# A change to a kernel

A Trainium2 kernel in raw Bass. Each change is traced through the code before it is run; then its result is given, and at the end why.

## The inputs

From the reference program:

~~~python
kernel_name = 'mk_flamingo_gated_d4_seqx_r8_5ed4c8'
~~~

The reference program's inputs, by name, type and shape:

~~~text
x: float32 [16, 128, 256]
ctx_2048: float32 [16, 128, 256]
g_xattn: float32 [4]
g_ffn: float32 [4]
L0_xattn_time_decay: float32 [256]
L0_xattn_time_first: float32 [256]
L0_ffn_input2: float32 [256, 256]
L0_ffn_scale: float32 []
L0_ffn_scale1: float32 []
L1_xattn_Wh: float32 [2, 128, 128]
L1_xattn_wg_w: float32 [256, 256]
L1_xattn_wo_w: float32 [256, 256]
L1_xattn_gn_gamma: float32 [256]
L1_xattn_gn_beta: float32 [256]
L1_ffn_gate_w: float32 [256, 32]
L1_ffn_wg: float32 [32, 256, 96]
L1_ffn_wu: float32 [32, 256, 96]
L1_ffn_wd: float32 [32, 96, 256]
L1_ffn_sg: float32 [256, 192]
L1_ffn_su: float32 [256, 192]
L1_ffn_sd: float32 [192, 256]
L2_ffn_gate_w: float32 [704, 256]
L2_ffn_up_w: float32 [704, 256]
L2_ffn_down_w: float32 [256, 704]
L2_ffn_gate_s: float32 [704]
L2_ffn_up_s: float32 [704]
L2_ffn_down_s: float32 [256]
L3_ffn_gate_w: float32 [1024, 256]
L3_ffn_gate_b: float32 [1024]
L3_ffn_val_w: float32 [1024, 256]
L3_ffn_val_b: float32 [1024]
L3_ffn_out_w: float32 [256, 1024]
L3_ffn_out_b: float32 [256]
~~~

## The kernel

This version passes the check below. Parts that the changes do not touch are left out, as marked.

~~~python
from contextlib import ExitStack
import concourse.bass as bass
from concourse import mybir
B, T, C = 16, 128, 256
P = 128
CH = C // P
GB = 4
NG = B // GB
W = GB * T
EPS = 1e-5
GN_EPS = 1e-3
F32 = mybir.dt.float32
# ... lines 13 to 18 left out
class Steps:
    def __init__(self, eng, sem, base=0, guard=None):
        self.eng, self.sem, self.base, self.guard, self.n = eng, sem, base, guard, 0
# ... lines 22 to 44 left out
class Phase:
    def __init__(self, nc, ctx, name):
        self.nc, self.ctx, self.name = nc, ctx, name
        self.sems = []
        ctx.callback(self.clear)
    def clear(self):
        nums = sorted(self.sems)
# ... lines 52 to 57 left out
    def sem(self, name):
        s = self.ctx.enter_context(self.nc.semaphore(f"{self.name}_{name}"))
        self.sems.append(s.num)
        return s
    def sb(self, name, shape, dt=F32):
        return self.ctx.enter_context(self.nc.sbuf_tensor(f"{self.name}_{name}", shape, dt))
    def ps(self, name, shape, dt=F32):
        return self.ctx.enter_context(self.nc.psum_tensor(f"{self.name}_ps_{name}", shape, dt))
class Norm:
    GUESS = float(0x5F3759DF)
    def __init__(self, ph, stats, eps, scale=1.0):
        self.stats, self.eps, self.scale = stats, eps, scale
        self.mean = ph.sb("mean", [P, B])
        self.rstd = ph.sb("rstd", [P, B])
        self.t = ph.sb("norm_tmp", [P, 4, B])
        self.chain = ph.sem("norm_chain")
# ... lines 74 to 87 left out
        for _ in range(3):
# ... lines 89 to 101 left out
def load_phase(nc, ctx, a, g):
    ph = Phase(nc, ctx, "load")
    loaded = ph.sem("loaded")
# ... lines 105 to 108 left out
    with nc.Block() as block:
        @block.sync
        def _(sp):
            sp.dma_start(g.x[:], a["x"].rearrange("b t c -> t b c")).then_inc(loaded, 16)
            sp.dma_start(gates_in[:], a["gates"]).then_inc(loaded, 16)
            sp.dma_start(g.ident[:], a["ident"]).then_inc(loaded, 16)
            sp.wait_ge(loaded, 48)
        @block.scalar
        def _(act):
            act.wait_ge(loaded, 48)
            nc.scalar.activation(g.gates[:], gates_in[:], ACT.Tanh).then_inc(tanh_done, 1)
        @block.vector
        def _(dve):
            dve.wait_ge(loaded, 48)
            nc.vector.tensor_copy(g.ident_bf[:], g.ident[:]).then_inc(bf_done, 1)
            row_stats(nc, dve, g, stats)
def wkv_phase(nc, ctx, a, g):
    ph = Phase(nc, ctx, "wkv")
# ... lines 127 to 137 left out
    sb = ph.sb("sb", [P, 2, CH, W])
# ... lines 139 to 159 left out
    with nc.Block() as block:
        @block.sync
        def _(sp):
            sp.dma_start(decay_in[:], a["decay"]).then_inc(decay_loaded, 16)
            for k in range(2):
                sp.dma_start(v[:, k], v_dram[k]).then_inc(v_loaded[k], 16)
            with sp.Fori(1, NG // 2) as j:
                for k in range(2):
                    sp.wait_ge(x_done, (2 * j + k - 1) * GB)
                    sp.dma_start(v[:, k], v_dram[2 * j + k]).then_inc(v_loaded[k], 16)
        @block.scalar
        def _(act):
            act.wait_ge(decay_loaded, 16)
            nc.scalar.activation(ch[:, 0], decay_in[:, 0], ACT.Exp).then_inc(exp_td, 1)
            act.wait_ge(exp_td, 1)
            nc.scalar.activation(ch[:, 1], ch[:, 0], ACT.Exp, scale=-1.0).then_inc(exp_w, 1)
            act.wait_ge(ch_ready, 2)
            with act.Fori(0, NG // 2) as j:
                for k in range(2):
                    act.wait_ge(k_ready, 2 * j + k + 1)
                    for h in range(CH):
                        nc.scalar.activation(e1[:, k, h], psk[k][:, h], ACT.Exp, bias=ch[:, 3, h:h + 1])
                        ins = nc.scalar.activation(e2[:, k, h], psk[k][:, h], ACT.Exp, bias=ch[:, 4, h:h + 1])
                    ins.then_inc(e_ready, 1)
        @block.gpsimd
        def _(pool):
            with pool.Fori(0, NG // 2) as j:
                for k in range(2):
                    pool.wait_ge(e_ready, 2 * j + k + 1)
                    pool.wait_ge(v_loaded[k], 16 * j + 16)
                    nc.gpsimd.tensor_tensor(e1v[:, k], e1[:, k], v[:, k], ALU.mult)
                    nc.gpsimd.tensor_tensor(e2v[:, k], e2[:, k], v[:, k], ALU.mult).then_inc(ev_ready, 1)
        @block.vector
        def _(dve):
# ... lines 194 to 198 left out
            nc.vector.tensor_tensor(ch[:, 4], decay_in[:, 1], ch[:, 2], ALU.subtract).then_inc(ch_ready, 1)
# ... lines 200 to 230 left out
        def _(pe):
            with pe.Fori(0, NG // 2) as j:
                for k in range(2):
                    for i in range(GB):
                        pe.wait_ge(xn_ready, (2 * j + k) * GB + i + 1)
                        for h in range(CH):
                            ins = nc.tensor.transpose(psk[k][:, h, i * T:(i + 1) * T],
                                                      xn[:, k, i, h * P:(h + 1) * P], g.ident[:])
                    ins.then_inc(k_ready, 1)
                for k in range(2):
                    pe.wait_ge(y_ready, 2 * j + k + 1)
                    for i in range(GB):
                        for h in range(CH):
                            ins = nc.tensor.transpose(psy[k][:, i, h * P:(h + 1) * P],
                                                      y[:, k, h, i * T:(i + 1) * T], g.ident[:])
                    ins.then_inc(yt_ready, 1)
# ... lines 247 to 249 left out
def fp8_phase(nc, ctx, a, g):
    ph = Phase(nc, ctx, "fp8")
# ... lines 252 to 255 left out
    scales = ph.sb("scales", [P, 2])
# ... lines 257 to 279 left out
    with nc.Block() as block:
        @block.sync
        def _(sp):
            sp.dma_start(w_in[:], a["fp8_w"]).then_inc(w_loaded, 16)
            sp.dma_start(scales[:], a["fp8_scales"]).then_inc(w_loaded, 16)
        @block.vector
        def _(dve):
# ... lines 287 to 294 left out
            nc.vector.tensor_copy(inv[:], scales[:]).then_inc(w_ready, 1)
# ... lines 296 to 311 left out
        def _(act):
            with act.Fori(0, NG // 2) as j:
                for k in range(2):
                    act.wait_ge(qt_made, 2 * j + k + 1)
                    nc.scalar.copy(qt[:, k], psq[k][:]).then_inc(qt_ready, 1)
        @block.tensor
        def _(pe):
            pe.wait_ge(w_ready, 1)
            with pe.Fori(0, NG // 2) as j:
                for k in range(2):
                    pe.wait_ge(q_ready, 2 * j + k + 1)
                    for i in range(GB):
                        for h in range(CH):
                            ins = nc.tensor.transpose(psq[k][:, h, i * T:(i + 1) * T],
                                                      q[:, k, i, h * P:(h + 1) * P], g.ident_bf[:])
                    ins.then_inc(qt_made, 1)
                for k in range(2):
                    pe.wait_ge(qt_ready, 2 * j + k + 1)
                    for i in range(GB):
                        for h in range(CH):
                            ins = nc.tensor.matmul(psy[k][:, i], qt[:, k, h, i * T:(i + 1) * T], wq[:, h],
                                                   start=(h == 0), stop=(h == CH - 1))
                    ins.then_inc(y_ready, 1)
RH = 2
def retention_scores_phase(nc, ctx, a, g):
    ph = Phase(nc, ctx, "scores")
# ... lines 338 to 343 left out
    xt = ph.sb("xt", [P, CH, W])
# ... lines 345 to 354 left out
    xt_made = ph.sem("xt_made")
    xt_ready = ph.sem("xt_ready")
# ... lines 357 to 367 left out
    with nc.Block() as block:
        @block.sync
        def _(sp):
            sp.dma_start(wh[:], a["ret_wh"]).then_inc(w_loaded, 16)
            sp.dma_start(wg[:], a["ret_wg"]).then_inc(w_loaded, 16)
            sp.dma_start(mask[:], a["ret_mask"]).then_inc(w_loaded, 16)
            for k in range(2):
                sp.dma_start(ct[:, k], c_dram[k]).then_inc(c_loaded[k], 16)
            with sp.Fori(1, NG // 2) as j:
                for k in range(2):
                    sp.wait_ge(v_made, 2 * j + k - 1)
                    sp.dma_start(ct[:, k], c_dram[2 * j + k]).then_inc(c_loaded[k], 16)
        @block.vector
        def _(dve):
            norm.on_vector(nc, dve)
            with dve.Fori(0, NG) as n:
                for i in range(GB):
                    norm.apply(nc, xn[:, i], g.x, n * GB + i).then_inc(xn_ready, 1)
                dve.wait_ge(k_made, n + 1)
                nc.vector.tensor_copy(kt[:], ps_c[:]).then_inc(k_ready, 1)
                dve.wait_ge(v_made, n + 1)
                nc.vector.tensor_copy(g.v[:, bass.ds(n * GB, GB)].rearrange("p b c -> p (b c)"),
                                      ps_b[:].rearrange("p a b -> p (a b)")).then_inc(v_ready, 1)
            dve.wait_ge(s_made, NG)
            dve.wait_ge(w_loaded, 48)
            step = Steps(dve, chain)
            step(nc.vector.tensor_tensor(masked[:], ps_s[:], mask[:], ALU.mult))
            step(nc.vector.scalar_tensor_tensor(masked[:], masked[:], -1.0, masked[:], ALU.mult, ALU.max))
            step(nc.vector.tensor_scalar(g.at[:], masked[:], 1.0, None, ALU.max))
            dve.wait_ge(v_ready, NG)
        @block.scalar
        def _(act):
            with act.Fori(0, NG) as n:
                act.wait_ge(xt_made, n + 1)
                nc.scalar.copy(xt[:], ps_a[:]).then_inc(xt_ready, 1)
                act.wait_ge(q_made, n + 1)
                nc.scalar.copy(qt[:], ps_b[:]).then_inc(q_ready, 1)
                act.wait_ge(w_made, n + 1)
                nc.scalar.activation(g.w[:, bass.ds(n * GB, GB)].rearrange("p b c -> p (b c)"),
                                     ps_c[:].rearrange("p a b -> p (a b)"), ACT.Relu).then_inc(w_ready, 1)
            act.wait_ge(w_ready, NG)
        @block.tensor
        def _(pe):
            pe.wait_ge(w_loaded, 48)
            def group(j, k, first, last):
# ... lines 413 to 418 left out
                ins.then_inc(xt_made, 1)
# ... lines 420 to 425 left out
                pe.wait_ge(xt_ready, n + 1)
                if not (first is True):
                    pe.wait_ge(v_ready, n)
                for h in range(RH):
                    ins = nc.tensor.matmul(ps_b[:, h], wh[:, h], xt[:, h], start=True, stop=True)
# ... lines 431 to 433 left out
                for i in range(GB):
                    for h in range(CH):
                        ins = nc.tensor.matmul(wide[:, i * C:(i + 1) * C], xt[:, h, i * T:(i + 1) * T], wg[:, h],
# ... lines 437 to 455 left out
def retention_out_phase(nc, ctx, a, g):
    ph = Phase(nc, ctx, "ret")
# ... lines 458 to 463 left out
    yt = ph.sb("yt", [P, 2, CH, W])
    yn = ph.sb("yn", [P, 2, GB, C])
# ... lines 466 to 471 stand in the diff
    y_ready = ph.sem("y_ready")
    yt_made = ph.sem("yt_made")
# ... lines 474 to 480 left out
    with nc.Block() as block:
        @block.sync
        def _(sp):
# ... lines 484 to 489 stand in the diff
                for k in range(2):
                    act.wait_ge(o_made, 2 * j + k + 1)
                    dst = o[:, bass.ds((2 * j + k) * GB, GB)].rearrange("p b (h c) -> p h b c", h=RH)
                    nc.scalar.copy(dst, pso[k][:]).then_inc(o_ready, 1)
            with act.Fori(0, NG // 2) as j:
                for k in range(2):
                    act.wait_ge(yt_made, 2 * j + k + 1)
                    nc.scalar.copy(yt[:, k], pso[k][:].rearrange("p h b c -> p h (b c)")).then_inc(yt_ready, 1)
        @block.vector
        def _(dve):
            with dve.Fori(0, NG) as n:
# ... lines 501 to 506 left out
            with dve.Fori(0, NG // 2) as j:
                step = Steps(dve, chain, per * j)
                for k in range(2):
# ... lines 510 to 514 left out
                    nc.vector.tensor_tensor(yn[:, k], yn[:, k], g.w[:, bass.ds(n * GB, GB)], ALU.mult).then_inc(
                        y_ready, 1)
                for k in range(2):
                    n = 2 * j + k
                    dve.wait_ge(z_ready, n + 1)
                    for i in range(GB):
                        b = n * GB + i
                        step(nc.vector.scalar_tensor_tensor(g.x[:, b], psz[k][:, i], g.gates[:, 1:2], g.x[:, b],
# ... lines 523 to 526 left out
        def _(pe):
            for n in range(NG):
# ... lines 529 to 534 left out
            pe.wait_ge(o_ready, NG)
            pe.wait_ge(w_loaded, 48)
            with pe.Fori(0, NG // 2) as j:
# ... lines 538 to 552 left out
def retention_phase(nc, ctx, a, g):
    ph = Phase(nc, ctx, "keep")
# ... lines 555 to 557 left out
    with ExitStack() as inner:
        retention_scores_phase(nc, inner, a, g)
    with ExitStack() as inner:
        retention_out_phase(nc, inner, a, g)
TOK = B * T
# ... lines 563 to 580 stand in the diff
        top = ph.sb("top", [P, GB, 8])
        total = ph.sb("total", [P, GB, 1])
        comb = ph.sb("comb", [P, GB, NE])
        comb_high = ph.sb("comb_high", [P, GB, NE], F32R)
        parts = ph.sb("parts", [P, 2, GB, CR])
        psl = [ph.ps(f"l{i}", [P, GB, NE]) for i in range(2)]
        psc = [ph.ps(f"c{i}", [P, W]) for i in range(2)]
# ... lines 588 to 593 left out
        comb_made = ph.sem("comb_made")
        comb_ready = ph.sem("comb_ready")
# ... lines 596 to 605 stand in the diff
            if router:
                nc.vector.memset(scores[:, :, :, NE:NE + PADS], -3.0).then_inc(pads_ready, 1)
# ... lines 608 to 610 left out
                nc.vector.memset(parts[:, :, :, CR - 1:CR], 0.0).then_inc(pads_ready, 1)
                dve.wait_ge(pads_ready, 4)
            with dve.Fori(0, NG // 2) as j:
# ... lines 614 to 620 stand in the diff
                        dve.wait_ge(scores_ready, 2 * j + k + 1)
                        for i in range(GB):
# ... lines 623 to 634 left out
                        step(nc.vector.tensor_tensor(comb[:], comb[:], total[:].to_broadcast([P, GB, NE]), ALU.mult))
                        step(nc.vector.tensor_copy(comb_high[:], comb[:]))
# ... lines 637 to 651 stand in the diff
                        act.wait_ge(pads_ready, 4)
                        nc.scalar.activation(scores[:, k, :, 0:NE], psl[k][:], ACT.Sigmoid).then_inc(scores_ready, 1)
                    for k in range(2):
                        n = 2 * j + k
                        act.wait_ge(comb_made, n + 1)
                        nc.scalar.copy(g.cbt[:, bass.ds(n * W, W)], psc[k][0:CR, :]).then_inc(comb_ready, 1)
            act.wait_ge(high_ready, NG)
            if router:
# ... lines 660 to 673 stand in the diff
                pe.wait_ge(w_loaded, 16)
            with pe.Fori(0, NG // 2) as j:
                for k in range(2):
                    for i in range(GB):
                        pe.wait_ge(xn_ready, (2 * j + k) * GB + i + 1)
                        for h in range(CH):
                            ins = nc.tensor.transpose(psx[k][:, h, i * T:(i + 1) * T],
                                                      xn[:, k, i, h * P:(h + 1) * P], g.ident[:])
                    ins.then_inc(xt_made, 1)
                if router:
                    for k in range(2):
                        pe.wait_ge(xt_ready, 2 * j + k + 1)
                        for i in range(GB):
                            for h in range(CH):
                                ins = nc.tensor.matmul(psl[k][:, i], xt[:, k, h, i * T:(i + 1) * T], gate_w[:, h],
                                                       start=(h == 0), stop=(h == CH - 1))
                        ins.then_inc(logits_ready, 1)
                    for k in range(2):
                        pe.wait_ge(parts_ready, 2 * j + k + 1)
# ... lines 693 to 707 stand in the diff
    hid_h = ph.sb("hid_h", [P, 2, W], F32R)
    hid_l = ph.sb("hid_l", [P, 2, W], F32R)
# ... lines 710 to 719 stand in the diff
    silu_ready = ph.sem("silu_ready")
    prod_ready = ph.sem("prod_ready")
# ... lines 722 to 724 left out
    down_done = ph.sem("down_done")
    x_done = ph.sem("x_done")
# ... lines 727 to 745 stand in the diff
    with nc.Block() as block:
# ... lines 747 to 764 stand in the diff
            into = (grp + 1) % 2
            return [x[:, t, cols] for x in (raw, high[into], low[into])], pieces[grp + 1] + (c - 1) * n + t
        def over_chunks(eng, grp, body, peel):
            if peel == 0:
                body(0)
            with eng.Fori(1 if peel == 0 else 0, CHUNKS if peel == 0 else CHUNKS - 1) as c:
                body(c)
            if peel:
# ... lines 773 to 781 stand in the diff
                        idx = counts[grp] + n * c + t
                        act.wait_ge(gu_made, idx + 1)
                        act.wait_ge(prod_ready, done(idx - 2))
                        u = starts[grp] + t
                        kw = {"scale": unit[:, 0, u:u + 1]} if scales else {}
                        nc.scalar.activation(silu[:, t % 2], psg[t % 2][:], ACT.Silu, **kw).then_inc(silu_ready, 1)
                        if grp + 1 < len(groups) and not isinstance(c, int) and t < groups[grp + 1]:
                            (src, dst, _), before = piece(grp, c, t)
                            act.wait_ge(loaded, 16 * (grp + 1))
                            act.wait_ge(down_done, done(counts[grp] - 1))
                            nc.scalar.copy(dst, src).then_inc(high_ready, 1)
                        act.wait_ge(hid_ready, done(idx))
                        act.wait_ge(down_done, done(idx - 2))
                        nc.scalar.copy(hid_h[:, t % 2], hid[:, t % 2]).then_inc(hid_h_ready, 1)
                over_chunks(act, grp, body, 0)
        @block.gpsimd
        def _(pool):
            for grp, n in enumerate(groups):
                def body(c):
                    for t in range(n):
                        idx = counts[grp] + n * c + t
                        pool.wait_ge(hid_h_ready, idx + 1)
                        nc.gpsimd.tensor_tensor(hid_l[:, t % 2], hid[:, t % 2], hid_h[:, t % 2],
                                                ALU.subtract).then_inc(hid_l_ready, 1)
                        if grp + 1 < len(groups) and not isinstance(c, int) and t < groups[grp + 1]:
                            (src, part, dst), before = piece(grp, c, t)
                            pool.wait_ge(high_ready, before + 1)
                            nc.gpsimd.tensor_tensor(dst, src, part, ALU.subtract).then_inc(low_ready, 1)
                over_chunks(pool, grp, body, 0)
        @block.vector
# ... lines 812 to 827 stand in the diff
                ys = psy[:].rearrange("p (b c) -> p b c", c=C)
                if scales:
                    wide = down[:].rearrange("p (o c) -> p o c", o=1).to_broadcast([P, GB, C])
                    nc.vector.tensor_tensor(scaled[:], ys, wide, ALU.mult).then_inc(chain, 1)
                    dve.wait_ge(chain, CHUNKS * grp + c + 1)
                    nc.vector.tensor_tensor(xs, scaled[:], xs, ALU.add).then_inc(x_done, 1)
                else:
                    nc.vector.scalar_tensor_tensor(xs, ys, g.gates[:, gate:gate + 1], xs, ALU.mult,
                                                   ALU.add).then_inc(x_done, 1)
                if grp == len(groups) - 1:
                    dve.wait_ge(x_done, AHEAD + CHUNKS * grp + c + 1)
                    for i in range(GB):
                        nc.vector.bn_stats(g.stats[:, c * GB + i], g.x[:, c * GB + i]).then_inc(stats_done, 1)
            for grp, n in enumerate(groups):
                def body(c):
                    for t in range(n):
# ... lines 844 to 846 left out
                        if combine:
# ... lines 848 to 852 left out
                        else:
                            u = starts[grp] + t
                            nc.vector.scalar_tensor_tensor(hid[:, t % 2], psu[t % 2][:], unit[:, 1, u:u + 1],
                                                           silu[:, t % 2], ALU.mult, ALU.mult).then_inc(hid_ready, 1)
                            nc.vector.engine_nop().then_inc(prod_ready, 1)
                        if t == 0:
                            if not isinstance(c, int):
                                residual(grp, c - 1)
                            elif grp:
                                residual(grp - 1, CHUNKS - 1)
                over_chunks(dve, grp, body, 0)
            residual(len(groups) - 1, CHUNKS - 1)
            dve.wait_ge(stats_done, B)
# ... lines 866 to 879 stand in the diff
                    m = 0
                    for h in range(CH):
                        at = slice(off + h * P, off + (h + 1) * P)
                        for wt, xt in ((wh, g.xh), (wl, g.xh), (wh, g.xl)):
                            ins = nc.tensor.matmul(dst[:], wt[:, t, at], xt[:, h, cols], start=(m == 0),
                                                   stop=(m == 3 * CH - 1))
                            m += 1
                if combine:
                    u = starts[grp] + t
                    ins = nc.tensor.matmul(psc[t % 2][:], sel[:, u * P:(u + 1) * P], g.cbt[:, cols], start=True,
                                           stop=True)
                ins.then_inc(gu_made, 1)
            def down_product(grp, c, t):
                n, wh, wl = groups[grp], high[grp % 2], low[grp % 2]
                idx = counts[grp] + n * c + t
                pe.wait_ge(hid_l_ready, done(idx))
                if t == 0:
                    pe.wait_ge(x_done, AHEAD + CHUNKS * grp + c)
# ... lines 898 to 906 left out
            for grp, n in enumerate(groups):
                def body(c):
                    for t in range(n):
# ... lines 910 to 913 left out
                        elif grp + 1 < len(groups):
                            up(grp + 1, 0, t + 2 - n)
                        down_product(grp, c, t)
                over_chunks(pe, grp, body, CHUNKS - 1)
def experts_phase(nc, ctx, a, g):
    ph = Phase(nc, ctx, "exp")
# ... lines 920 to 937 stand in the diff
NGRP = T // BLK
MAXROW = 3 * HT
# ... lines 940 to 943 left out
def channel_attention_phase(nc, ctx, a, g):
    ph = Phase(nc, ctx, "ca")
    norm = Norm(ph, g.stats, EPS)
    rstd_s = ph.sb("rstd_s", [P, B])
    sel_raw = ph.sb("sel_raw", [P, 2, NGRP, P])
    sel = ph.sb("sel", [P, 2, NGRP, P], F32R)
# ... lines 950 to 971 left out
    psq = ph.ps("q", [P, 2, 2 * C])
    psm = ph.ps("m", [P, 4 * C])
# ... lines 974 to 979 stand in the diff
    stats_done = ph.sem("stats_done")
    passed = ph.sem("passed")
# ... lines 982 to 998 left out
    high_ready = ph.sem("high_ready")
    low_ready = {True: ph.sem("low_by_vector"), False: ph.sem("low_by_pool")}
# ... lines 1001 to 1004 left out
    xt_made = ph.sem("xt_made")
# ... lines 1006 to 1010 left out
    def wait_low(eng, b, n):
        if n < 0:
            b, n = b - 1, n + NS
        if within(b):
            mine = n in ON_VECTOR
            same = [t for t in range(NS) if (t in ON_VECTOR) == mine]
            eng.wait_ge(low_ready[mine], len(same) * b + same.index(n) + 1)
    def take_low(eng, engine, b, n):
        mine = n in ON_VECTOR
        eng.wait_ge(high_ready, NS * b + n + 1)
        wait(eng, av_done, NS * b + n + 1 - BUFS)
        engine.tensor_tensor(prob_l[:, n % BUFS], prob[:, n % BUFS], prob_h[:, n % BUFS],
                             ALU.subtract).then_inc(low_ready[mine], 1)
    with nc.Block() as block:
        @block.sync
        def _(sp):
            sp.dma_start(sel_raw[:], a["ca_sel"]).then_inc(const_loaded, 16)
# ... lines 1028 to 1057 left out
                if within(b + 2):
                    block_k(1)
            body(-3, 1)
# ... lines 1061 to 1067 stand in the diff
            def body(b, k):
                for n in range(NS):
# ... lines 1070 to 1077 left out
                    if n == 1 and within(b + 2):
# ... lines 1079 to 1084 left out
                        nc.gpsimd.tensor_tensor(vparts[:, k, 1], vin[:, k], vparts[:, k, 0], ALU.subtract).then_inc(
# ... lines 1086 to 1096 left out
        def _(dve):
# ... lines 1098 to 1101 left out
            step(nc.vector.tensor_copy(sel[:], sel_raw[:]))
# ... lines 1103 to 1107 left out
            def body(b, k):
# ... lines 1109 to 1129 left out
                def make_q():
# ... lines 1131 to 1135 left out
                    nc.vector.tensor_tensor(ql[:], q[:], qh[:], ALU.subtract).then_inc(q_ready, 1)
# ... lines 1137 to 1145 left out
                def residual():
                    n = b - 2
                    dve.wait_ge(xt_made, b - 1)
# ... lines 1149 to 1177 left out
        def _(act):
            def body(b, k):
                def evacuate(pair):
# ... lines 1181 to 1183 left out
                    nc.scalar.copy(osb[:, 2 * pair:2 * pair + 2], pso[0:VC, 2 * pair:2 * pair + 2]).then_inc(
                        o_ready, 1)
                for n in range(NS):
# ... lines 1187 to 1194 left out
                    if within(b):
                        act.wait_ge(prob_ready, NS * b + n + 1)
                        wait(act, av_done, NS * b + n + 1 - BUFS)
                        nc.scalar.copy(prob_h[:, n % BUFS], prob[:, n % BUFS]).then_inc(high_ready, 1)
# ... lines 1199 to 1202 left out
        def _(pe):
            pe.wait_ge(const_ready, 1)
            def body(b, k):
# ... lines 1206 to 1272 left out
                def transpose_result():
# ... lines 1274 to 1277 left out
                    ins.then_inc(xt_made, 1)
# ... lines 1279 to 1308 left out
def causal_attention_phase(nc, ctx, a, g):
    ph = Phase(nc, ctx, "causal")
# ... lines 1311 to 1354 left out
    xt_made = ph.sem("xt_made")
# ... lines 1356 to 1358 left out
    with nc.Block() as block:
        @block.sync
        def _(sp):
            sp.dma_start(hmask[:], a["causal_hmask"]).then_inc(const_loaded, 16)
            sp.dma_start(tri_in[:], a["causal_tri"]).then_inc(const_loaded, 16)
            k_dram = a["ctx_t"].rearrange("h p (b t) -> b p h t", t=T)
            def body(b, k):
                wait(sp, kz_steps, HH * (b - 1))
                sp.sem_inc(passed, 1)
                wait(sp, vz_steps, CH * (b - 1))
                sp.sem_inc(passed, 1)
                sp.dma_start(kin[:, k], k_dram[b]).then_inc(kv_loaded[k], 16)
                sp.dma_start(vin[:, k], a["ctx"][b]).then_inc(kv_loaded[k], 16)
            pipeline(sp, 0, B - 1, B, 2, 0, body)
# ... lines 1373 to 1399 left out
        def _(dve):
# ... lines 1401 to 1405 left out
            def body(b, k):
                step = Steps(dve, chain, NDVE * (b + 2))
                other = (k + 1) % 2
                def shift(h):
# ... lines 1410 to 1414 left out
                    nc.vector.tensor_tensor(s[:, h], pss[h][:], mx[:, h].to_broadcast([P, HH, T]),
                                            ALU.subtract).then_inc(s_ready, 1)
# ... lines 1417 to 1422 left out
                if within(b + 2):
                    wait(dve, qt_made, b + 2)
                    nc.vector.tensor_scalar(q[:], g.x[:, b + 2], norm.mean[:, bass.ds(b + 2, 1)],
                                            rstd_s[:, bass.ds(b + 2, 1)], ALU.subtract, ALU.mult).then_inc(q_ready, 1)
                if within(b + 1):
                    shift(0)
                if within(b - 1):
# ... lines 1430 to 1432 left out
                    dve.wait_ge(xt_made, b)
# ... lines 1434 to 1447 left out
        def _(act):
            def body(b, k):
# ... lines 1450 to 1456 left out
                def transposed(u):
                    act.wait_ge(pt_made, NQ * b + u + 1)
                    wait(act, av_done, NQ * (b - 1) + u + 1)
                    nc.scalar.copy(pt[:, u * QH:(u + 1) * QH], psp[u % 2][:]).then_inc(pt_ready, 1)
                if within(b - 1):
                    act.wait_ge(av_done, NQ * b)
                    wait(act, xt_made, b - 1)
                    nc.scalar.copy(ot[:], pso[:]).then_inc(ot_ready, 1)
                for h in range(CH):
# ... lines 1466 to 1468 left out
                    if h == 1 and within(b + 2):
                        act.wait_ge(qt_made, b + 3)
                        nc.scalar.copy(qt[k][:], psq[:].rearrange("p (h t) -> p h t", t=T)).then_inc(qt_ready, 1)
# ... lines 1472 to 1475 left out
        def _(pe):
            pe.wait_ge(const_ready, 1)
            def body(b, k):
# ... lines 1479 to 1507 left out
                for u in range(NQ):
# ... lines 1509 to 1514 left out
                    if u == 1 and within(b - 1):
# ... lines 1516 to 1520 left out
                        ins.then_inc(xt_made, 1)
# ... lines 1522 to 1535 left out
def bit_phase(nc, ctx, a, g):
    ph = Phase(nc, ctx, "bit")
# ... lines 1538 to 1592 left out
    with nc.Block() as block:
        @block.sync
        def _(sp):
            for n in range(3):
                if n == 2:
                    sp.wait_ge(w_free, 1)
                sp.dma_start(w_in[n % 2][:], a[names[n]]).then_inc(w_loaded[n % 2], 16)
            for n, name in enumerate(("bit_gate_b", "bit_val_b")):
                sp.dma_start(bias[n][:], a[name]).then_inc(b_loaded, 16)
            sp.dma_start(out_bias[:], a["bit_out_b"]).then_inc(b_loaded, 16)
            with sp.Fori(0, B) as b:
                sp.wait_ge(x_ready, b + 1)
                sp.dma_start(g.out[b], g.x[:, b]).then_inc(stored, 16)
            sp.wait_ge(stored, 16 * B)
# ... lines 1607 to 1611 left out
        def _(dve):
# ... lines 1613 to 1615 left out
            for n in range(3):
# ... lines 1617 to 1624 left out
                nc.vector.tensor_scalar(wq[n][:], w[:], MAGIC_ROUND, None, ALU.subtract).then_inc(w_free, 1)
# ... lines 1626 to 1664 left out
        def _(act):
            def body(b, k):
# ... lines 1667 to 1674 left out
                if within(b - 1):
                    act.wait_ge(ht_made, b)
                    wait(act, y_made, b - 2)
                    nc.scalar.copy(qht[:, other], ps_t[:]).then_inc(ht_ready, 1)
                if within(b + 2):
                    act.wait_ge(qt_made, b + 3)
                    wait(act, gv_made, b + 1)
                    nc.scalar.copy(qxt[:, k], ps_q[:]).then_inc(qt_ready, 1)
            pipeline(act, -2, B, B, 3, 2, body)
        @block.gpsimd
        def _(pool):
            pool.wait_ge(b_loaded, 48)
            def body(b, k):
                pool.wait_ge(val_ready, b + 1)
                nc.gpsimd.tensor_tensor(val[:, k], val[:, k], bias[1][:], ALU.add).then_inc(biased, 1)
                pool.wait_ge(silu_ready, b + 1)
                pool.wait_ge(biased, b + 1)
                wait(pool, h_ready, b - 1)
                nc.gpsimd.tensor_tensor(hid[:, k], act_g[:, k], val[:, k], ALU.mult).then_inc(hid_ready, 1)
            pipeline(pool, 0, B - 1, B, 2, 0, body)
# ... lines 1695 to 1736 left out
def store_phase(nc, ctx, a, g):
    ph = Phase(nc, ctx, "store")
# ... lines 1739 to 1741 left out
        def _(sp):
            sp.dma_start(g.out.rearrange("b t c -> t b c"), g.x[:]).then_inc(stored, 16)
            sp.wait_ge(stored, 16)
class Shared:
# ... lines 1746 to 1750 left out
def program(nc, a, out, phases=None):
    g = Shared()
    g.out = out
    with ExitStack() as outer:
# ... lines 1755 to 1760 stand in the diff
        for phase in phases or PHASES:
            with ExitStack() as ctx:
                phase(nc, ctx, a, g)
def lay_out(x, ctx_2048, g_xattn, g_ffn, **w):
# ... lines 1765 to 1771 left out
    a["gates"] = rows(np.concatenate([g_xattn, g_ffn]))
# ... lines 1773 to 1789 left out
    d = d / np.sqrt(d.sum(-1))[:, None, :] / np.sqrt(C // RH)
    a["ret_mask"] = np.ascontiguousarray(d.transpose(2, 0, 1).astype(np.float32))
    def gated(gate, up, down, tiles):
        out = np.zeros((tiles, P, 3 * C), np.float32)
        for n, m in enumerate((gate, up)):
            wide = np.zeros((C, tiles * P), np.float32)
            wide[:, :m.shape[1]] = m
            out[:, :, n * C:(n + 1) * C] = wide.reshape(CH, P, tiles, P).transpose(2, 1, 0, 3).reshape(tiles, P, C)
        tall = np.zeros((tiles * P, C), np.float32)
        tall[:down.shape[0]] = down
        out[:, :, 2 * C:] = tall.reshape(tiles, P, C)
# ... lines 1801 to 1804 left out
    tiles = -(-units // P)
    a["moe_gate_w"] = contraction(w["L1_ffn_gate_w"])
    a["moe_w"] = gated(side_by_side(w["L1_ffn_wg"], w["L1_ffn_sg"]), side_by_side(w["L1_ffn_wu"], w["L1_ffn_su"]),
                       np.concatenate([np.asarray(w["L1_ffn_wd"]).reshape(NE * FE, C), np.asarray(w["L1_ffn_sd"])]),
                       tiles)
    owner = np.minimum(np.arange(tiles * P) // FE, NE)
    one = (np.arange(NE + 1)[:, None] == owner[None, :]).astype(np.float32)
    a["moe_sel"] = np.concatenate([one, one])
    inter = w["L2_ffn_gate_w"].shape[0]
    tiles = -(-inter // P)
    a["swi_w"] = gated(np.asarray(w["L2_ffn_gate_w"]).T, np.asarray(w["L2_ffn_up_w"]).T,
                       np.asarray(w["L2_ffn_down_w"]).T, tiles)
    unit = np.zeros((2, tiles * P), np.float32)
    unit[0, :inter], unit[1, :inter] = w["L2_ffn_gate_s"], w["L2_ffn_up_s"]
    a["swi_unit"] = np.ascontiguousarray(unit.reshape(2, tiles, P).transpose(2, 0, 1))
    a["swi_down"] = rows(w["L2_ffn_down_s"])
    ctx = np.asarray(ctx_2048)
# ... lines 1822 to 1828 left out
    sel = np.zeros((P, 2, NGRP, NBLK, BLK // HT, HT), np.float32)
    for grp in range(NGRP):
# ... lines 1831 to 1860 left out
~~~

## The check

Each version is built for the chip and then run in the instruction-level simulator with its race detector on. The run must end, and the outputs must be finite and agree with the reference within bounds. A version can fail by a data race, a semaphore race, a deadlock, NaN or inf, wrong values, a read of memory that it has not written, or a refusal by the build. The simulator fills memory that was never written with NaN and refuses most reads of bytes that still belong to an earlier tile.

## Change 1, to the kernel above

~~~diff
--- before.py
+++ after.py
@@ -466,6 +466,7 @@
     pso = [ph.ps(f"o{i}", [P, RH, GB, P]) for i in range(2)]
     psz = [ph.ps(f"z{i}", [P, GB, C]) for i in range(2)]
     w_loaded = ph.sem("w_loaded")
+    next_loaded = ph.sem("next_loaded")
     o_made = ph.sem("o_made")
     o_ready = ph.sem("o_ready")
     o_stats = ph.sem("o_stats")
@@ -484,6 +485,8 @@
             sp.dma_start(wo[:], a["ret_wo"]).then_inc(w_loaded, 16)
             sp.dma_start(gamma[:], a["ret_gamma"]).then_inc(w_loaded, 16)
             sp.dma_start(beta[:], a["ret_beta"]).then_inc(w_loaded, 16)
+            prefetch(sp, g, a, "moe_w", MOE_GROUPS, next_loaded)
+            sp.wait_ge(next_loaded, 16)
         @block.scalar
         def _(act):
             with act.Fori(0, NG // 2) as j:
@@ -563,18 +566,44 @@
 NE, TOP, FE, FS = 32, 6, 96, 192
 CR = 2 * (NE + 1)
 PADS = 8
-def split_norm(nc, ctx, a, g, name, router):
+CHUNKS = TOK // W
+MOE_GROUPS = (6, 6, 6, 4, 4)
+SWI_GROUPS = (6,)
+class Gated:
+    def __init__(self, ph, name, groups, weights, gate, combine=None, scales=None):
+        assert all(n % 2 == 0 for n in groups) and sorted(groups, reverse=True) == list(groups)
+        self.name, self.groups, self.weights, self.gate = name, groups, weights, gate
+        self.combine, self.scales, self.tiles = combine, scales, sum(groups)
+        self.high = ph.sb("high0", [P, groups[0], 3 * C], F32R)
+        self.low = ph.sb("low0", [P, groups[0], 3 * C], F32R)
+        if combine:
+            self.sel = ph.sb("sel", [CR, self.tiles * P], F32R)
+        if scales:
+            self.unit = ph.sb("unit", [P, 2, self.tiles])
+            self.down = ph.sb("down", [P, C])
+def prefetch(sp, g, a, weights, groups, loaded):
+    src = a[weights][0:groups[0]].rearrange("n p w -> p n w")
+    sp.dma_start(g.raw[:, 0:groups[0]], src).then_inc(loaded, 16)
+def split_norm(nc, ctx, a, g, name, ffn, router):
     ph = Phase(nc, ctx, name)
     norm = Norm(ph, g.stats, EPS)
     xn = ph.sb("xn", [P, 2, GB, C])
-    xt = ph.sb("xt", [P, 2, CH, W])
     psx = [ph.ps(f"x{i}", [P, CH, W]) for i in range(2)]
     xn_ready = ph.sem("xn_ready")
     xt_made = ph.sem("xt_made")
-    xt_ready = ph.sem("xt_ready")
     high_ready = ph.sem("high_ready")
     low_ready = ph.sem("low_ready")
+    w_high = ph.sem("w_high")
+    w_low = ph.sem("w_low")
+    small_loaded = ph.sem("small_loaded")
+    small_ready = ph.sem("small_ready")
+    if ffn.combine:
+        sel_raw = ph.sb("sel_raw", [CR, ffn.tiles * P])
+    if ffn.scales:
+        down_in = ph.sb("down_in", [P, C])
     if router:
+        xt = ph.sb("xt", [P, 2, CH, W])
+        xt_ready = ph.sem("xt_ready")
         gate_w = ph.sb("gate_w", [P, CH, NE])
         scores = ph.sb("scores", [P, 2, GB, NE + PADS])
         kept = ph.sb("kept", [P, 2, GB, NE + PADS])
@@ -596,10 +625,15 @@
         chain = ph.sem("chain")
         per = 2 * (GB + 3 + 1 + GB + 4 + 1)
     with nc.Block() as block:
-        if router:
-            @block.sync
-            def _(sp):
+        @block.sync
+        def _(sp):
+            if router:
                 sp.dma_start(gate_w[:], a["moe_gate_w"]).then_inc(w_loaded, 16)
+            if ffn.combine:
+                sp.dma_start(sel_raw[:], a[ffn.combine]).then_inc(small_loaded, 16)
+            if ffn.scales:
+                sp.dma_start(ffn.unit[:], a[ffn.scales[0]]).then_inc(small_loaded, 16)
+                sp.dma_start(down_in[:], a[ffn.scales[1]]).then_inc(small_loaded, 16)
         @block.vector
         def _(dve):
             norm.on_vector(nc, dve)
@@ -614,7 +648,11 @@
                 for k in range(2):
                     for i in range(GB):
                         norm.apply(nc, xn[:, k, i], g.x, (2 * j + k) * GB + i).then_inc(xn_ready, 1)
-                dve.wait_ge(xt_made, 2 * j + 2)
+                for k in range(2):
+                    n = 2 * j + k
+                    dve.wait_ge(high_ready, n + 1)
+                    nc.vector.tensor_tensor(g.xl[:, :, bass.ds(n * W, W)], psx[k][:], g.xh[:, :, bass.ds(n * W, W)],
+                                            ALU.subtract).then_inc(low_ready, 1)
                 if router:
                     step = Steps(dve, chain, per * j)
                     for k in range(2):
@@ -637,15 +675,26 @@
                         step(nc.vector.tensor_copy(parts[:, k, :, 0:NE], comb_high[:]))
                         nc.vector.tensor_tensor(parts[:, k, :, NE + 1:2 * NE + 1], comb[:], comb_high[:],
                                                 ALU.subtract).then_inc(parts_ready, 1)
+            dve.wait_ge(low_ready, NG)
+            if ffn.combine:
+                dve.wait_ge(small_loaded, 16)
+                nc.vector.tensor_copy(ffn.sel[:], sel_raw[:]).then_inc(small_ready, 1)
+            if ffn.scales:
+                dve.wait_ge(small_loaded, 32)
+                nc.vector.tensor_scalar(ffn.down[:], down_in[:], g.gates[:, ffn.gate:ffn.gate + 1], None,
+                                        ALU.mult).then_inc(small_ready, 1)
+            dve.wait_ge(small_ready, 1)
         @block.scalar
         def _(act):
+            for t in range(ffn.groups[0]):
+                nc.scalar.copy(ffn.high[:, t], g.raw[:, t]).then_inc(w_high, 1)
             with act.Fori(0, NG // 2) as j:
                 for k in range(2):
                     n = 2 * j + k
                     act.wait_ge(xt_made, n + 1)
-                    nc.scalar.copy(xt[:, k], psx[k][:]).then_inc(xt_ready, 1)
-                    act.wait_ge(xt_ready, n + 1)
-                    nc.scalar.copy(g.xh[:, :, bass.ds(n * W, W)], xt[:, k]).then_inc(high_ready, 1)
+                    if router:
+                        nc.scalar.copy(xt[:, k], psx[k][:]).then_inc(xt_ready, 1)
+                    nc.scalar.copy(g.xh[:, :, bass.ds(n * W, W)], psx[k][:]).then_inc(high_ready, 1)
                 if router:
                     for k in range(2):
                         act.wait_ge(logits_ready, 2 * j + k + 1)
@@ -660,14 +709,10 @@
                 act.wait_ge(comb_ready, NG)
         @block.gpsimd
         def _(pool):
-            with pool.Fori(0, NG // 2) as j:
-                for k in range(2):
-                    n = 2 * j + k
-                    pool.wait_ge(high_ready, n + 1)
-                    for h in range(CH):
-                        nc.gpsimd.tensor_tensor(g.xl[:, h, bass.ds(n * W, W)], xt[:, k, h],
-                                                g.xh[:, h, bass.ds(n * W, W)], ALU.subtract).then_inc(low_ready, 1)
-            pool.wait_ge(low_ready, CH * NG)
+            for t in range(ffn.groups[0]):
+                pool.wait_ge(w_high, t + 1)
+                nc.gpsimd.tensor_tensor(ffn.low[:, t], g.raw[:, t], ffn.high[:, t], ALU.subtract).then_inc(w_low, 1)
+            pool.wait_ge(w_low, ffn.groups[0])
         @block.tensor
         def _(pe):
             if router:
@@ -693,15 +738,15 @@
                         for i in range(GB):
                             ins = nc.tensor.transpose(psc[k][0:CR, i * T:(i + 1) * T], parts[:, k, i], g.ident[:])
                         ins.then_inc(comb_made, 1)
-                pe.wait_ge(low_ready, 2 * CH * j + 2 * CH)
-def gated_ffn(nc, ctx, a, g, name, groups, weights, gate, combine=None, scales=None):
-    assert all(n % 2 == 0 for n in groups) and sorted(groups, reverse=True) == list(groups)
-    ph = Phase(nc, ctx, name)
-    most = max(groups)
-    tiles = sum(groups)
-    raw = ph.sb("raw", [P, most, 3 * C])
-    high = [ph.sb(f"high{i}", [P, most, 3 * C], F32R) for i in range(min(2, len(groups)))]
-    low = [ph.sb(f"low{i}", [P, most, 3 * C], F32R) for i in range(min(2, len(groups)))]
+                pe.wait_ge(low_ready, 2 * j + 2)
+def gated_ffn(nc, ctx, a, g, ffn):
+    ph = Phase(nc, ctx, ffn.name)
+    groups, gate, combine, scales = ffn.groups, ffn.gate, ffn.combine, ffn.scales
+    raw = g.raw
+    high, low = [ffn.high], [ffn.low]
+    if len(groups) > 1:
+        high.append(ph.sb("high1", [P, groups[1], 3 * C], F32R))
+        low.append(ph.sb("low1", [P, groups[1], 3 * C], F32R))
     silu = ph.sb("silu", [P, 2, W])
     prod = ph.sb("prod", [P, 2, W])
     hid = ph.sb("hid", [P, 2, W])
@@ -710,10 +755,7 @@
     psg = [ph.ps(f"g{i}", [P, W]) for i in range(2)]
     psu = [ph.ps(f"u{i}", [P, W]) for i in range(2)]
     psy = ph.ps("y", [P, GB * C])
-    tile_loaded = [ph.sem(f"tile_loaded{t}") for t in range(groups[0])]
     loaded = ph.sem("loaded")
-    small_loaded = ph.sem("small_loaded")
-    small_ready = ph.sem("small_ready")
     high_ready = ph.sem("high_ready")
     low_ready = ph.sem("low_ready")
     gu_made = ph.sem("gu_made")
@@ -727,19 +769,14 @@
     stats_done = ph.sem("stats_done")
     chain = ph.sem("chain")
     if combine:
-        sel_raw = ph.sb("sel_raw", [CR, tiles * P])
-        sel = ph.sb("sel", [CR, tiles * P], F32R)
+        sel = ffn.sel
         psc = [ph.ps(f"c{i}", [P, W]) for i in range(2)]
     if scales:
-        unit = ph.sb("unit", [P, 2, tiles])
-        down_in = ph.sb("down_in", [P, C])
-        down = ph.sb("down", [P, C])
+        unit, down = ffn.unit, ffn.down
         scaled = ph.sb("scaled", [P, GB, C])
-    CHUNKS = TOK // W
     starts = [sum(groups[:i]) for i in range(len(groups))]
     counts = [CHUNKS * s for s in starts]
-    pieces = [0] + [groups[0] + (CHUNKS - 1) * sum(groups[1:i]) for i in range(1, len(groups))]
-    SMALLS = 2 if scales else 1
+    pieces = [0] + [(CHUNKS - 1) * sum(groups[1:i]) for i in range(1, len(groups))]
     AHEAD = 2
     def done(idx):
         return AHEAD + idx + 1
@@ -747,18 +784,11 @@
         @block.sync
         def _(sp):
             for grp, n in enumerate(groups):
+                if grp > 1:
+                    sp.wait_ge(low_ready, pieces[grp])
                 if grp:
-                    sp.wait_ge(low_ready, pieces[grp])
-                    src = a[weights][starts[grp]:starts[grp] + n].rearrange("n p w -> p n w")
+                    src = a[ffn.weights][starts[grp]:starts[grp] + n].rearrange("n p w -> p n w")
                     sp.dma_start(raw[:, 0:n], src).then_inc(loaded, 16)
-                else:
-                    for t in range(n):
-                        sp.dma_start(raw[:, t], a[weights][t]).then_inc(tile_loaded[t], 16)
-                if grp == 0 and combine:
-                    sp.dma_start(sel_raw[:], a[combine]).then_inc(small_loaded, 16)
-                if grp == 0 and scales:
-                    sp.dma_start(unit[:], a[scales[0]]).then_inc(small_loaded, 16)
-                    sp.dma_start(down_in[:], a[scales[1]]).then_inc(small_loaded, 16)
         def piece(grp, c, t):
             cols = bass.ds((c - 1) * C, C)
             n = groups[grp + 1]
@@ -773,9 +803,6 @@
                 body(CHUNKS - 1)
         @block.scalar
         def _(act):
-            for t in range(groups[0]):
-                act.wait_ge(tile_loaded[t], 16)
-                nc.scalar.copy(high[0][:, t], raw[:, t]).then_inc(high_ready, 1)
             for grp, n in enumerate(groups):
                 def body(c):
                     for t in range(n):
@@ -812,16 +839,6 @@
         def _(dve):
             for sem in (prod_ready, hid_ready, hid_l_ready, x_done):
                 dve.sem_inc(sem, AHEAD)
-            dve.wait_ge(small_loaded, 16 * SMALLS)
-            if scales:
-                nc.vector.tensor_scalar(down[:], down_in[:], g.gates[:, gate:gate + 1], None, ALU.mult).then_inc(
-                    small_ready, 1)
-                dve.wait_ge(small_ready, 1)
-            for t in range(groups[0]):
-                dve.wait_ge(high_ready, t + 1)
-                nc.vector.tensor_tensor(low[0][:, t], raw[:, t], high[0][:, t], ALU.subtract).then_inc(low_ready, 1)
-                if combine and t == 0:
-                    nc.vector.tensor_copy(sel[:], sel_raw[:]).then_inc(small_ready, 1)
             def residual(grp, c):
                 dve.wait_ge(down_done, done(counts[grp] + groups[grp] * (c + 1) - 1))
                 xs = g.x[:, bass.ds(c * GB, GB)]
@@ -866,14 +883,11 @@
         @block.tensor
         def _(pe):
             pe.sem_inc(down_done, AHEAD)
-            pe.wait_ge(small_ready, 1)
             def up(grp, c, t):
                 n, wh, wl = groups[grp], high[grp % 2], low[grp % 2]
                 idx = counts[grp] + n * c + t
                 pe.wait_ge(hid_ready, done(idx - 2))
-                if grp == 0:
-                    pe.wait_ge(low_ready, t + 1)
-                else:
+                if grp:
                     pe.wait_ge(low_ready, pieces[grp] + (CHUNKS - 2) * n + t + 1)
                 cols = bass.ds(c * W, W)
                 for dst, off in ((psg[t % 2], 0), (psu[t % 2], C)):
@@ -920,18 +934,20 @@
     g.xh = ph.sb("xh", [P, CH, TOK], F32R)
     g.xl = ph.sb("xl", [P, CH, TOK], F32R)
     g.cbt = ph.sb("cbt", [CR, TOK], F32R)
+    ffn = Gated(ph, "moe", MOE_GROUPS, "moe_w", 5, combine="moe_sel")
     with ExitStack() as inner:
-        split_norm(nc, inner, a, g, "router", True)
+        split_norm(nc, inner, a, g, "router", ffn, True)
     with ExitStack() as inner:
-        gated_ffn(nc, inner, a, g, "moe", [6, 6, 6, 4, 4], "moe_w", 5, combine="moe_sel")
+        gated_ffn(nc, inner, a, g, ffn)
 def swiglu_phase(nc, ctx, a, g):
     ph = Phase(nc, ctx, "swi")
     g.xh = ph.sb("xh", [P, CH, TOK], F32R)
     g.xl = ph.sb("xl", [P, CH, TOK], F32R)
+    ffn = Gated(ph, "ffn", SWI_GROUPS, "swi_w", 6, scales=("swi_unit", "swi_down"))
     with ExitStack() as inner:
-        split_norm(nc, inner, a, g, "swi_norm", False)
+        split_norm(nc, inner, a, g, "swi_norm", ffn, False)
     with ExitStack() as inner:
-        gated_ffn(nc, inner, a, g, "ffn", [6], "swi_w", 6, scales=("swi_unit", "swi_down"))
+        gated_ffn(nc, inner, a, g, ffn)
 HT = 8
 BLK = 32
 NBLK = P // BLK
@@ -974,6 +990,7 @@
     pss = ph.ps("s", [P, 4 * C])
     pso = ph.ps("o", [P, NGRP, C])
     const_loaded = ph.sem("const_loaded")
+    next_loaded = ph.sem("next_loaded")
     k_loaded = [ph.sem(f"k_loaded{i}") for i in range(2)]
     setup = ph.sem("setup")
     const_ready = ph.sem("const_ready")
@@ -1061,7 +1078,9 @@
             for b in (-2, -1):
                 sp.wait_ge(zeros_ready, b + 3)
                 body(b, b % 2)
+            prefetch(sp, g, a, "swi_w", SWI_GROUPS, next_loaded)
             pipeline(sp, 0, B, B, 1, 3, body)
+            sp.wait_ge(next_loaded, 16)
         @block.gpsimd
         def _(pool):
             pool.wait_ge(const_loaded, 32)
@@ -1755,6 +1774,7 @@
         whole = Phase(nc, outer, "all")
         g.x = whole.sb("x", [P, B, C])
         g.stats = whole.sb("stats", [P, B, 6])
+        g.raw = whole.sb("raw", [P, max(MOE_GROUPS + SWI_GROUPS), 3 * C])
         g.gates = whole.sb("gates", [P, 8])
         g.ident = whole.sb("ident", [P, P])
         g.ident_bf = whole.sb("ident_bf", [P, P], BF16)
~~~

### Trace

1. The hunks, in order.
   - `retention_out_phase`: new semaphore `next_loaded`; SP adds a DMA of `moe_w` tiles 0..5 into `g.raw`, then waits 16.
   - Constants `CHUNKS`, `MOE_GROUPS`, `SWI_GROUPS`; class `Gated` (buffers `high0`, `low0`, `sel`, `unit`, `down`); `prefetch`.
   - `split_norm`: `xt` and `xt_ready` only for the router; new `w_high`, `w_low`, `small_loaded`, `small_ready`, `sel_raw`, `down_in`.
   - Its engines: SP loads the small inputs; DVE computes `g.xl` from `psx` and prepares `sel` or `down`; ACT copies `g.raw` to `ffn.high` and `psx` to `g.xh`; Pool writes `ffn.low`; PE waits `low_ready` at `2 * j + 2`.
   - `gated_ffn`: takes `ffn`, raw is `g.raw`; the group 0 load and split go, with `tile_loaded` and the small semaphores; `pieces` loses `groups[0]`; SP, ACT, DVE and PE prologues shrink.
   - `experts_phase`, `swiglu_phase`: build a `Gated` before the inner stacks.
   - `channel_attention_phase`: `next_loaded` and a prefetch of `swi_w`.
   - `program`: `g.raw` of [128, 6, 768] fp32 for the whole run.

2. Names and shapes. `TOK // W` = 2048 / 512 = 4 chunks. `MOE_GROUPS` sums to 26 tiles; 32·96 + 192 = 3264 units make 26 tiles of 128. The assert compares a sorted list with `list(groups)`, so a tuple passes. `max(MOE_GROUPS + SWI_GROUPS)` is 6. `Gated` takes its buffers from the phases named exp and swi, while `high1` comes from the inner phase moe, so names stay distinct. The argument order at both calls fits the signature.

3. Space. `g.raw` takes 6·768·4 = 18432 bytes per partition. In the MoE products: x 16 KiB, raw 18, xh and xl 32, cbt 8, high0 and low0 36, sel 13, high1 and low1 36, and silu, prod, hid, hid_h, hid_l 20, which gives 179 KiB plus small parts, against about 208 KiB usable. The router step has 123 KiB of the shared ones, plus xn 8, xt 8, sel_raw 13 and small parts. Both fit. For channel attention, causal attention and bit the buffer lists are left out, so their growth by 18 KiB cannot be totalled.

4. Prefetch before the router. Who fills `g.raw` before `nc.scalar.copy(ffn.high[:, t], g.raw[:, t])`, which has no wait? `prefetch(sp, g, a, "moe_w", MOE_GROUPS, next_loaded)` moves `a[weights][0:6]` in the retention block, and `sp.wait_ge(next_loaded, 16)` holds SP until the full 16 arrive; the Trainium skill's DMA page says that only the full count means that all data landed. The consumer is in a later block, joined with the others at the block boundary. The passing code relies on that boundary for `g.w` and `g.x` as well, and here too the wait itself lies inside the block, so completion is known to SP before it leaves. `PHASES` is left out; the L1 and L2 names in `lay_out` fit retention before experts and swiglu after both, and channel attention before swiglu is likely.

5. Second prefetch. `swi_w` goes into the same `g.raw` during channel attention. Could experts still be reading it? The last raw reads there are Pool subtractions for group 4, and PE in group 4 waits `low_ready` up to 48 + 2·4 + 3 + 1 = 60, all of 3·(6+6+4+4) = 60 pieces. They are finished before that phase ends. SP's closing `sp.wait_ge(next_loaded, 16)` covers the landing.

6. Weight split in `split_norm`. ACT: six copies, each `w_high` +1. Pool at t waits `w_high` t + 1, so t=0 needs 1 and t=5 needs 6, then writes `ffn.low`; finally it waits `w_low` 6. Each has one incrementing engine. All operands are in SBUF, so Pool is legal. ACT's copies wait for nothing, so no cycle starts there.

7. The `psx` handshake, j=0. DVE writes 8 xn slices; PE transposes to `psx[0]`, `psx[1]`, `xt_made` 1 and 2. ACT waits 1, copies `xt[0]` (router) and `g.xh`, `high_ready` 1. DVE waits 1 and reads `psx[0]` with `g.xh`. Do ACT and DVE meet on a bank? Each `psx` is [128, 2, 512] fp32, two full banks; when DVE reads `psx[0]`, ACT's read of it has signalled, and of the two ACT can be at most on `psx[1]`. For n=1 DVE waits 2. No shared bank.
   ACT's xt read of `psx` in the router: could it outlive DVE's signal? PE waits `xt_ready` for both k before the matmuls, ahead of the next transposes, so that read is ordered too.

8. Reuse in j=1 (the last trip, as NG is 4). PE ends j=0 with `low_ready` at 2, and 4 after j=1; DVE's increments are 1, 2, 3, 4. So `psx` is rewritten only after both readers. Is `xn` safe without `dve.wait_ge(xt_made, 2 * j + 2)`? DVE waits `high_ready` 2, whose increment follows ACT's wait on `xt_made` 2, so the transposes that read xn are done. `xt[k]` is rewritten in j=1 only after ACT's `logits_ready` waits of j=0, which follow the matmuls.

9. Progress with the router. DVE's low step needs only ACT's copies; ACT then waits `logits_ready`, PE produces it from `xt_ready`; DVE waits `scores_ready`, PE waits `parts_ready`, ACT waits `comb_made`, PE gives it, and PE's `low_ready` wait is already met by DVE's earlier step. No cycle. Without the router the chain is shorter, and ACT no longer touches `xt`.

10. Operand legality of the new subtraction: one PSUM input, one SBUF input, output in SBUF, all [128, 2, 512]. The PSUM page of the Trainium skill allows one PSUM tensor input on VectorE. xl is produced from the exact transposed value less its rounded part, as before, and goes to an F32R buffer.

11. Small inputs. For MoE `small_loaded` reaches 16 and DVE then copies `sel_raw`; for swiglu it waits 32, both DMAs, so `unit` has landed too. `down` reads `g.gates`, filled in the load phase. `dve.wait_ge(small_ready, 1)` closes the last write before the block ends. Readers in `gated_ffn` use the same objects via `sel = ffn.sel` and `unit, down = ffn.unit, ffn.down`.

12. `gated_ffn` counts. `pieces` = [0, 0, 18, 36, 48]. Previously the first split gave 6 increments and each entry after the first had 6 more; both are gone together. SP loads group 1 at once: group 0 raw was last read in `split_norm`, by ACT and Pool, and Pool waited `w_low` 6. Group 2 waits 18, group 3 waits 36, group 4 waits 48, each the full count of the preceding pieces; Pool's read follows ACT's through `high_ready` `before + 1`.
    ACT in group 0 waits `loaded` 16, met by group 1's DMA; in group 3, 64, met by the fourth. For c=1, t=0 Pool waits `high_ready` 1; for c=3, t=5, 18. PE's first `up` of group 1 waits 0 + 12 + 1 = 13, the piece c=3, t=0, so all three column slices of tile 0 are done. Group 4 waits from 57.

13. Removed waits. PE loses `small_ready` and the group 0 `low_ready`; sel, high0 and low0 were finished in the earlier block. PE's first `up` still waits `hid_ready` 1, met by DVE's `sem_inc`. `hid_l_ready` gets DVE's 2 first; Pool's increments come behind `hid_h_ready`, itself behind DVE's `hid_ready`, so the order holds. `low_ready` now has Pool as its only incrementer. Buffer reuse of high[0] in group 1 still waits `down_done` at `done(counts[1] - 1)` and fits groups[2] = 6.

14. Weighing. No step found a fault. The riskiest new access is DVE's read of `psx` beside ACT and PE, closed by `dve.wait_ge(high_ready, n + 1)` and PE's `low_ready` at `2 * j + 2`; next is the reload of `g.raw` at group 1, closed by Pool's wait on `w_low`. What stays open is SBUF space in the phases whose buffers are left out. The forecast is a pass.

Verdict before the run: it passes the check (chance of passing: 86 in 100).

### Result

The version passed the check.

## Why change 1 passed

A near version failed with a data race:

~~~text
PsumBankConflict: PSUM bank conflict (core 0): DVE READ(router_ps_x0) and the earlier Activation READ(router_ps_x0) both use PSUM bank 0, partitions 0-31, and nothing orders them: the earlier instruction is Activation instruction #51 and engine DVE is only synchronized with Activation instructions through #50.
Prior Instruction I-2367 : ACT TensorCopy out=[dt.float32@router_xt_set:[[2048, 128], [1, 1024]]] in=[dt.float32@router_ps_x0_set:[[1024, 128], [1, 1024]]]  update:S[router_xt_ready]++1
[cut]
~~~

From that version to this one:

~~~diff
--- before.py
+++ after.py
@@ -693,7 +693,7 @@
                     n = 2 * j + k
                     act.wait_ge(xt_made, n + 1)
-                    nc.scalar.copy(g.xh[:, :, bass.ds(n * W, W)], psx[k][:]).then_inc(high_ready, 1)
                     if router:
                         nc.scalar.copy(xt[:, k], psx[k][:]).then_inc(xt_ready, 1)
+                    nc.scalar.copy(g.xh[:, :, bass.ds(n * W, W)], psx[k][:]).then_inc(high_ready, 1)
                 if router:
                     for k in range(2):
~~~

The riskiest place is `psx[k]` in the router, read three times: ACT's copy to `xt`, ACT's copy to `g.xh`, and DVE's new subtraction. DVE waits only `dve.wait_ge(high_ready, n + 1)`. In this version the `xt` copy is issued first, and the `g.xh` copy that increments `high_ready` comes after it. The Trainium skill's PSUM page calls ScalarE's queue strict FIFO, so the signal from the later copy also covers the earlier one. `xt_ready` on PE does nothing for DVE.

The near version had these two copies swapped. Its `high_ready` fired from the first, while the `xt` copy followed. The message names that pair: DVE's read of `router_ps_x0` against ACT's `TensorCopy` I-2367 into `router_xt`, which updates `router_xt_ready`. That is Activation instruction #51, and DVE was "only synchronized with Activation instructions through #50".

Both accesses are reads. The rule comes from the message and the PSUM page, which agree: two engines on one bank and quadrant collide, reads against reads included. Before the change DVE did not read `psx`; Pool subtracted from `xt` in SBUF.

On a chip. No chip run of this version is shown, and a pass in the simulator leaves that open.

The trace in hindsight. The forecast was right. Step 7 decided it, but only in part. It asked of the `xt` read "could it outlive DVE's signal?" and answered with PE's `xt_ready` wait, which orders only the next transposes against that read. It listed ACT's copies in their order, `xt[0]` and then `g.xh` with `high_ready`, but never said that DVE's read is safe only because of that order, the order on which the near version failed. Steps 8 and 14 rest on the same waits.

The recounted 179 KiB, 60 pieces and the waits 13, 18 and 57 agree with the code. Step 3 left the space of the phases with omitted buffer lists open; the build accepts it. Step 4 rested on the left-out `PHASES` order; the result is consistent with it.

To carry over. When another engine becomes a reader of a PSUM tile that one engine reads several times, check that the semaphore it waits on is raised by the last of those reads or by a later signal that covers it, since two reads of one bank and quadrant also collide.
